# A change to a kernel

A Trainium2 kernel in raw Bass. Each change is traced through the code before it is run; then its result is given, and at the end why.

## The inputs

From the reference program:

~~~python
kernel_name = 'mk_hybrid_d1_jaxref_r8_71bbf6'
~~~

The reference program's inputs, by name, type and shape:

~~~text
L0_attn_a_in_features: float32 [8, 512, 128]
L0_attn_a_w_q: float32 [1024, 128]
L0_attn_a_w_k: float32 [1024, 128]
L0_attn_a_w_v: float32 [1024, 128]
L0_attn_a_w_o: float32 [128, 1024]
L0_attn_b_Wq: float32 [16, 128, 64]
L0_attn_b_Wk: float32 [16, 128, 64]
L0_attn_b_Wv: float32 [16, 128, 64]
L0_attn_b_Wo: float32 [1024, 128]
L0_attn_b_gamma: float32 [128]
L0_attn_b_beta: float32 [128]
L0_ffn_Win: float32 [128, 64]
L0_ffn_bin_: float32 [64]
L0_ffn_W1: float32 [64, 16]
L0_ffn_b1: float32 [64, 16]
L0_ffn_W2: float32 [64, 16]
L0_ffn_b2: float32 [64]
L0_ffn_Wout: float32 [64, 128]
L0_ffn_bout: float32 [128]
~~~

## The kernel

This version passes the check below. Parts that the changes do not touch are left out, as marked.

~~~python
from contextlib import ExitStack
import concourse.bass as bass
from concourse import mybir
F32 = mybir.dt.float32
F32R = mybir.dt.float32r
F16 = mybir.dt.float16
BF16 = mybir.dt.bfloat16
ALU = mybir.AluOpType
ACT = mybir.ActivationFunctionType
AX = mybir.AxisListType
P = 128
MASKED = -3.0e38
LN_EPS = 1e-5
LN_B_EPS = 1e-3
TINY = 1e-30
UNIT_ROWS = [(0, 1), (2,), (3,)]
NU = len(UNIT_ROWS)
SCORE_AT = {0: 0, 1: 256, 2: 0, 3: 0}
SCORE_N = {0: 256, 1: 256, 2: 384, 3: 512}
def unit_blocks(u):
    return [(i, j) for i in UNIT_ROWS[u] for j in range(i + 1)]
def hybrid_kernel(nc, x_in, a_wq, a_wk, a_wv, a_wo, b_wq, b_wk, b_wv, b_wo, gamma, beta,
                  f_win, f_bin, f_w1, f_b1, f_w2, f_b2, f_wout, f_bout, out):
    B, S, D = x_in.shape
    H, _, E = b_wq.shape
    O = a_wq.shape[0]
    M, INNER = f_w1.shape
    QB = S // P
    NT = B * QB
    OC = O // P
    HP = H // 2
    PAIRS = B * HP
    J = INNER // 2
    SLOTS = 2 * HP
    assert D == P and S == 4 * P and 2 * E == P and 2 * M == P and H * E == O
    with ExitStack() as ctx:
        def sb(name, shape, dt=F32):
            return ctx.enter_context(nc.sbuf_tensor(name, shape, dt))
        sems = {}
        def sem(name):
            if name not in sems:
                sems[name] = ctx.enter_context(nc.semaphore(name))
            return sems[name]
        def wait(eng, name, count):
            if isinstance(count, int) and count <= 0:
                return
            eng.wait_ge(sem(name), count)
        bank = [ctx.enter_context(nc.psum_tensor(f"bank{i}", [P, 512], F32)) for i in range(8)]
# ... lines 49 to 80 left out
        yt = sb("yt", [P, B * S])
        xt_hi = sb("xt_hi", [P, B * S], F32R)
        xt_lo = sb("xt_lo", [P, B * S], F32R)
# ... lines 84 to 86 left out
        def split_product(pe, dst, lhs_hi, lhs_lo, rhs_hi, rhs_lo, start=True, stop=True):
            pe.matmul(dst, lhs_hi, rhs_hi, start=start, stop=False)
            pe.matmul(dst, lhs_hi, rhs_lo, start=False, stop=False)
            return pe.matmul(dst, lhs_lo, rhs_hi, start=False, stop=stop)
        def scores(pe, dst, u, g_hi, g_lo, x_hi, x_lo, at):
            for i in UNIT_ROWS[u]:
                c, n = SCORE_AT[i], SCORE_N[i]
                split_product(pe, dst[:, c:c + n], g_hi[:, i * P:(i + 1) * P], g_lo[:, i * P:(i + 1) * P],
                              x_hi[:, bass.ds(at, n)], x_lo[:, bass.ds(at, n)], stop=False)
                last = pe.matmul(dst[:, c + i * P:c + (i + 1) * P], ident_bf[:, :], mask_bf[:, :],
                                 start=False, stop=True)
            return last
# ... lines 99 to 112 left out
        def transposes(pe, dst, src, n):
            for k in range(n):
                last = pe.transpose(dst[:, k * P:(k + 1) * P], src[:, k * P:(k + 1) * P], ident[:, :])
            return last
# ... lines 117 to 125 left out
        def prepare_loads_scalar(act):
            for dst, src in a_loads:
                act.dma_start(dst, src).then_inc(sem(LOADED_A), 16)
# ... lines 129 to 180 left out
        def prepare_scalar(act):
            act.wait_ge(sem("qk_a_ps"), 1)
            act.activation(qk_a[:, :], bank[0][:, 0:P], ACT.Copy, scale=float(O) ** -0.5).then_inc(sem("qk_a"), 1)
            act.wait_ge(sem("qk_a"), 1)
            act.copy(qk_a_hi[:, :], qk_a[:, :]).then_inc(sem("qk_a_hi"), 1)
            for k in range(2):
                act.wait_ge(sem("wqk_b_t_ps"), k + 1)
                act.copy(wq_b_t[:, 4 * k:4 * k + 4, :], bank[3 + k][:, :]).then_inc(sem("wq_b_t"), 1)
            act.wait_ge(sem(LOADED_F), ALL_F)
            act.copy(win_hi[:, :], win2[:, :, :]).then_inc(sem("win_hi"), 1)
            for k in range(4):
                act.wait_ge(sem("qk_b_ps"), k + 1)
                hs = slice(k // 2 * 8 + k % 2, k // 2 * 8 + 8, 2)
                act.activation(qk_b[:, hs, :], bank[1 + k][:, :], ACT.Copy, scale=float(E) ** -0.5)\
                    .then_inc(sem("qk_b"), 1)
                act.wait_ge(sem("qk_b"), k + 1)
                act.copy(qk_b_parts[:, hs, 0, :], qk_b[:, hs, :]).then_inc(sem("qk_b_hi"), 1)
            act.wait_ge(sem("wv_b_scaled"), 1)
            act.copy(wv_b_hi[:, :], wv_b[:, :, :]).then_inc(sem("wv_b_hi"), 1)
            act.wait_ge(sem("wo_b_scaled"), 1)
            act.copy(wo_b_parts[:, :, 0, :], wo_b[:, :, :]).then_inc(sem("wo_b_hi"), 1)
        def prepare_vector(dve):
            dve.wait_ge(sem("qk_a_hi"), 1)
# ... lines 204 to 217 left out
            dve.tensor_tensor(win_lo[:, :], win2[:, :, :].rearrange("p a m -> p (a m)"), win_hi[:, :].bitcast(F32),
                              ALU.subtract).then_inc(sem("win_lo"), 1)
            dve.wait_ge(sem("largest_all"), 1)
            dve.tensor_scalar_max(scale_up[:, :], largest_all[:, :], TINY).then_inc(sem("scale_up"), 1)
# ... lines 222 to 230 left out
            for k in range(4):
                dve.wait_ge(sem("qk_b_hi"), k + 1)
                hs = slice(k // 2 * 8 + k % 2, k // 2 * 8 + 8, 2)
                dve.tensor_tensor(qk_b_parts[:, hs, 1, :], qk_b[:, hs, :], qk_b_parts[:, hs, 0, :].bitcast(F32),
                                  ALU.subtract).then_inc(sem("qk_b_lo"), 1)
            dve.wait_ge(sem("wv_b_hi"), 1)
            dve.tensor_tensor(wv_b_lo[:, :], wv_b[:, :, :].rearrange("p h e -> p (h e)"), wv_b_hi[:, :].bitcast(F32),
                              ALU.subtract).then_inc(sem("wv_b_lo"), 1)
            dve.wait_ge(sem("wo_b_hi"), 1)
            dve.tensor_tensor(wo_b_parts[:, :, 1, :], wo_b[:, :, :], wo_b_parts[:, :, 0, :].bitcast(F32),
                              ALU.subtract).then_inc(sem("wo_b_lo"), 1)
        class Norm:
            def __init__(self, name, eps):
# ... lines 244 to 248 left out
                self.rstd = sb(f"{name}_rstd", [P, QB])
                self.y = sb(f"{name}_y", [P, QB, P])
                self.settle = sb(f"{name}_settle", [P, 2])
        def norm_statistics(dve, norm, src, n):
            for i in range(QB):
                last = dve.bn_stats(norm.stats[:, i, :], src(i))
            last.then_inc(sem(f"{norm.name}_st"), 1)
            wait(dve, f"{norm.name}_y", n)
            wait(dve, f"{norm.name}_st", n + 1)
            dve.memset(norm.settle[:, 0:1], 0.0)
            for i in range(QB):
                last = dve.bn_aggr(norm.mean_var[:, i, :], norm.stats[:, i, :])
            last.then_inc(sem(f"{norm.name}_mv"), 1)
        def norm_apply(pool, norm, src, n, free=()):
            name = norm.name
            wait(pool, f"{name}_mv", n + 1)
            pool.tensor_tensor(norm.neg_mean[:, :], norm.mean_var[:, :, 0], minus_one[:, :], ALU.mult)\
                .then_inc(sem(f"{name}_small"), 1)
            pool.tensor_tensor(norm.var_eps[:, :], norm.mean_var[:, :, 1], norm.eps[:, :], ALU.add)\
                .then_inc(sem(f"{name}_small"), 1)
            wait(pool, f"{name}_small", 3 * n + 2)
            pool.tensor_tensor(norm.rstd[:, :], norm.var_eps[:, :], rs_power[:, :], ALU.pow)\
                .then_inc(sem(f"{name}_small"), 1)
            for s, c in free:
                wait(pool, s, c)
            wait(pool, f"{name}_small", 3 * n + 3)
            pool.tensor_tensor(norm.settle[:, 1:2], minus_one[:, 0:1], minus_one[:, 0:1], ALU.mult)
            for i in range(QB):
                last = pool.tensor_scalar(norm.y[:, i, :], src(i), norm.neg_mean[:, i:i + 1], norm.rstd[:, i:i + 1],
                                          ALU.add, ALU.mult)
            last.then_inc(sem(f"{name}_y"), 1)
        ffn_norm = Norm("fn", ln_eps)
# ... lines 281 to 283 left out
        ffn_relu = sb("ffn_relu", [P, 2, S])
        ffn_g = sb("ffn_g", [P, S])
        ffn_xb = sb("ffn_xb", [P, QB, P])
        x_attn = sb("x_attn", [P, QB, P])
        x_ffn = sb("x_ffn", [P, QB, P])
        x_done = sb("x_done", [P, QB, P])
        def seq(b):
            return bass.ds(b * QB, QB)
        def ffn_project_pe(pe, bk, n, before=()):
            wait(pe, f"fn_y", n + 1)
            for s, c in before:
                wait(pe, s, c)
            transposes(pe, bk, ffn_norm.y[:, :, :].rearrange("p a d -> p (a d)"), QB)\
                .then_inc(sem("f_xt_ps"), 1)
        def ffn_s_pe(pe, bk, n):
            wait(pe, "f_xt_lo", n + 1)
            split_product(pe, bk[:, :], win_hi[:, :], win_lo[:, :], ffn_x_hi[:, :], ffn_x_lo[:, :])\
                .then_inc(sem("f_s_ps"), 1)
        def ffn_out_pe(pe, bk, n):
            wait(pe, "f_add", J * n + J)
            for i in range(QB):
                last = pe.matmul(bk[:, i * P:(i + 1) * P], ffn_g[:, i * P:(i + 1) * P], wout2[:, :],
                                 start=True, stop=True)
            last.then_inc(sem("f_o_ps"), 1)
        def ffn_xhi_act(act, bk, n):
            wait(act, "f_xt_ps", n + 1)
            wait(act, "f_s_ps", n)
            act.copy(ffn_x_hi[:, :], bk[:, :]).then_inc(sem("f_xt_hi"), 1)
        def ffn_xlo_dve(dve, bk, n):
            wait(dve, "f_xt_hi", n + 1)
            dve.tensor_tensor(ffn_x_lo[:, :], bk[:, :], ffn_x_hi[:, :].bitcast(F32), ALU.subtract)\
                .then_inc(sem("f_xt_lo"), 1)
        def ffn_s_act(act, bk, n):
            wait(act, "f_s_ps", n + 1)
            wait(act, "f_relu", J * n)
            act.activation(ffn_s[:, :], bk[:, :], ACT.Identity, bias=bin_2[:, 0:1]).then_inc(sem("f_s"), 1)
        def ffn_relu_act(act, n, j):
            if j == 0:
                wait(act, "f_s", n + 1)
            wait(act, "f_add", J * n + max(j - 1, 0))
            act.activation(ffn_relu[:, j % 2, :], ffn_s[:, :], ACT.Relu, bias=b1_2[:, j:j + 1],
                           scale=w1_2[:, j:j + 1]).then_inc(sem("f_relu"), 1)
        def ffn_add_dve(dve, n, j):
            wait(dve, "f_relu", J * n + j + 1)
            if j == 0:
                wait(dve, "f_o_ps", n)
                dve.tensor_scalar(ffn_g[:, :], ffn_relu[:, 0, :], w2_2[:, 0:1], b2_2[:, 0:1], ALU.mult, ALU.add)\
                    .then_inc(sem("f_add"), 1)
            else:
                wait(dve, "f_add", J * n + j)
                dve.scalar_tensor_tensor(out=ffn_g[:, :], in0=ffn_relu[:, j % 2, :], scalar=w2_2[:, j:j + 1],
                                         in1=ffn_g[:, :], op0=ALU.mult, op1=ALU.add)\
                    .then_inc(sem("f_add"), 1)
        def ffn_xb_pool(pool, n, x_written):
            wait(pool, "f_x2", n)
            wait(pool, *x_written)
            pool.tensor_tensor(ffn_xb[:, :, :], x_ffn[:, :, :], bout_sb[:, :].unsqueeze(1).broadcast_to([P, QB, P]), ALU.add)\
                .then_inc(sem("f_xb"), 1)
        def ffn_x_dve(dve, bk, n, free=()):
            wait(dve, "f_o_ps", n + 1)
            wait(dve, "f_xb", n + 1)
            wait(dve, "kept", 16 * n)
            for s, c in free:
                wait(dve, s, c)
            dve.tensor_tensor(x_done[:, :, :], bk[:, :].rearrange("p (a d) -> p a d", d=P), ffn_xb[:, :, :], ALU.add)\
                .then_inc(sem("f_x2"), 1)
        at_norm = Norm("at", ln_eps)
        b_norm = Norm("bn", ln_eps)
        at_x = sb("at_x", [P, S])
        at_x_hi = sb("at_x_hi", [P, S], F32R)
        at_x_lo = sb("at_x_lo", [P, S], F32R)
        at_g_hi = sb("at_g_hi", [P, S], F32R)
        at_g_lo = sb("at_g_lo", [P, S], F32R)
# ... lines 357 to 360 left out
        at_rsum = sb("at_rsum", [P, QB])
        at_scale = sb("at_scale", [P, QB])
        SC, TR, GX, UO, FB = bank[0:3], bank[3:5], bank[5], bank[6], bank[7]
        def flat(norm):
            return norm.y[:, :, :].rearrange("p a d -> p (a d)")
        def front_sync(sp, b, attn, ffn):
            if attn:
                wait(sp, "at_x2", b)
                sp.dma_start(x_attn[:, :, :], x_tiles[:, seq(b), :]).then_inc(sem("x_in"), 16)
            if ffn:
                wait(sp, "f_x2", b)
                sp.dma_start(x_sb[:, seq(b - 1), :], x_done[:, :, :]).then_inc(sem("kept"), 16)
        def front_tensor(pe, b, attn, ffn):
            n, m = b, b - 1
            if attn:
                wait(pe, "at_y", n + 1)
                wait(pe, "at_g_lo", n)
                transposes(pe, GX, flat(at_norm), QB).then_inc(sem("at_xt_ps"), 1)
            if ffn:
                ffn_project_pe(pe, FB, m, before=[("bn_xt_lo", m)])
            if attn:
                wait(pe, "at_x_lo", n + 1)
                split_product(pe, GX[:, :], qk_a_hi[:, :], qk_a_lo[:, :], at_x_hi[:, :], at_x_lo[:, :])\
                    .then_inc(sem("at_g_ps"), 1)
                wait(pe, "at_x2", n)
                for i in range(QB):
                    last = pe.matmul(UO[:, i * P:(i + 1) * P], at_x[:, i * P:(i + 1) * P], vo_a[:, :],
                                     start=True, stop=True)
                last.then_inc(sem("at_v_ps"), 1)
            if ffn:
                ffn_s_pe(pe, FB, m)
            if attn:
                wait(pe, "at_g_lo", n + 1)
                for u in range(NU):
                    wait(pe, "at_p", NU * (n - 1) + u + 1)
                    scores(pe, SC[u], u, at_g_hi, at_g_lo, at_x_hi, at_x_lo, 0).then_inc(sem("at_s"), 1)
                for u in range(NU):
                    wait(pe, "at_p", NU * n + u + 1)
                    wait(pe, "at_pt_lo", NU * n + (u - 1 if u == 2 else 0))
                    transposes(pe, TR[u % 2], prob[u], len(unit_blocks(u))).then_inc(sem("at_pt"), 1)
                wait(pe, "at_v_lo", n + 1)
                for u in range(NU):
                    wait(pe, "at_pt_lo", NU * n + u + 1)
                    weighted_values(pe, lambda i: UO[:, i * P:(i + 1) * P], u,
                                    lambda j: at_v_hi[:, j, :], lambda j: at_v_lo[:, j, :])\
                        .then_inc(sem("at_pv"), 1)
            if ffn:
                ffn_out_pe(pe, FB, m)
                wait(pe, "bn_y", m + 1)
                transposes(pe, FB, flat(b_norm), QB).then_inc(sem("bn_xt_ps"), 1)
        def front_scalar(act, b, attn, ffn):
            n, m = b, b - 1
            def relus(*js):
                if ffn:
                    for j in js:
                        ffn_relu_act(act, m, j)
            if attn:
                wait(act, "at_xt_ps", n + 1)
                wait(act, "at_v_ps", n)
                act.copy(at_x[:, :], GX[:, :]).then_inc(sem("at_x"), 1)
                wait(act, "at_s", NU * n)
                act.copy(at_x_hi[:, :], GX[:, :]).then_inc(sem("at_x_hi"), 1)
            if ffn:
                ffn_xhi_act(act, FB, m)
            if attn:
                wait(act, "at_g_ps", n + 1)
                act.copy(at_g_hi[:, :], GX[:, :]).then_inc(sem("at_g_hi"), 1)
                wait(act, "at_v_ps", n + 1)
                act.copy(at_v_hi[:, :, :], UO[:, :]).then_inc(sem("at_v_hi"), 1)
            if ffn:
                ffn_s_act(act, FB, m)
            relus(0, 1)
            for u in range(NU):
                if attn:
                    wait(act, "at_m", NU * n + u + 1)
                    if u == 0:
                        wait(act, "at_rsum", n)
                    exponentials(act, SC[u], u, at_neg_max, at_sum).then_inc(sem("at_p"), 1)
                relus(2 + u)
            for u in range(NU):
                if attn:
                    wait(act, "at_pt", NU * n + u + 1)
                    wait(act, "at_pv", NU * (n - 1) + u + 1)
                    w = len(unit_blocks(u)) * P
                    act.copy(prob_t_hi[u][:, 0:w], TR[u % 2][:, 0:w]).then_inc(sem("at_pt_hi"), 1)
                relus(5 + u)
            if ffn:
                wait(act, "bn_xt_ps", m + 1)
                act.copy(yt[:, bass.ds(m * S, S)], FB[:, :]).then_inc(sem("bn_yt"), 1)
                act.copy(xt_hi[:, bass.ds(m * S, S)], FB[:, :]).then_inc(sem("bn_xt_hi"), 1)
        def front_vector(dve, b, attn, ffn):
            n, m = b, b - 1
            def adds(*js):
                if ffn:
                    for j in js:
                        ffn_add_dve(dve, m, j)
            if ffn:
                wait(dve, "at_x2", m + 1)
                norm_statistics(dve, ffn_norm, lambda i: x_ffn[:, i, :], m)
            if attn:
                wait(dve, "x_in", 16 * (n + 1))
                norm_statistics(dve, at_norm, lambda i: x_attn[:, i, :], n)
                wait(dve, "at_x_hi", n + 1)
                dve.tensor_tensor(at_x_lo[:, :], GX[:, :], at_x_hi[:, :].bitcast(F32), ALU.subtract)\
                    .then_inc(sem("at_x_lo"), 1)
            if ffn:
                ffn_xlo_dve(dve, FB, m)
            if attn:
                wait(dve, "at_g_hi", n + 1)
                dve.tensor_tensor(at_g_lo[:, :], GX[:, :], at_g_hi[:, :].bitcast(F32), ALU.subtract)\
                    .then_inc(sem("at_g_lo"), 1)
                wait(dve, "at_v_hi", n + 1)
                dve.tensor_tensor(at_v_lo[:, :, :], UO[:, :].rearrange("p (a d) -> p a d", d=P), at_v_hi[:, :, :],
                                  ALU.subtract).then_inc(sem("at_v_lo"), 1)
            adds(0)
            for u in range(NU):
# ... lines 477 to 491 left out
                dve.tensor_scalar(at_scale[:, :], at_rsum[:, :], scale_up[:, 0:1], None, ALU.mult)\
                    .then_inc(sem("at_scale"), 1)
            adds(7)
            if ffn:
                ffn_x_dve(dve, FB, m, free=[("bn_y", m)])
            if attn:
                wait(dve, "at_scale", n + 1)
                wait(dve, "at_pv", NU * n + NU)
                wait(dve, "at_y", n + 1)
                wait(dve, "f_xb", n)
                for i in range(QB):
                    last = dve.scalar_tensor_tensor(out=x_ffn[:, i, :], in0=UO[:, i * P:(i + 1) * P],
                                                    scalar=at_scale[:, i:i + 1], in1=x_attn[:, i, :],
                                                    op0=ALU.mult, op1=ALU.add)
                last.then_inc(sem("at_x2"), 1)
            if ffn:
                wait(dve, "f_x2", m + 1)
                norm_statistics(dve, b_norm, lambda i: x_done[:, i, :], m)
                wait(dve, "bn_xt_hi", m + 1)
                dve.tensor_tensor(xt_lo[:, bass.ds(m * S, S)], FB[:, :],
                                  xt_hi[:, bass.ds(m * S, S)].bitcast(F32), ALU.subtract)\
                    .then_inc(sem("bn_xt_lo"), 1)
        def front_gpsimd(pool, b, attn, ffn):
            n, m = b, b - 1
            if ffn:
                norm_apply(pool, ffn_norm, lambda i: x_ffn[:, i, :], m, free=[("f_xt_ps", m)])
            if attn:
                norm_apply(pool, at_norm, lambda i: x_attn[:, i, :], n, free=[("at_xt_ps", n)])
            if ffn:
                ffn_xb_pool(pool, m, ("at_x2", m + 1))
                norm_apply(pool, b_norm, lambda i: x_done[:, i, :], m, free=[("bn_xt_ps", m)])
        NS = 2 * NU
        staging = ExitStack()
        def staged(name, shape):
            return staging.enter_context(nc.sbuf_tensor(name, shape, F32))
# ... lines 527 to 539 left out
        LOADED_A, LOADED_B, LOADED_F = "load_a", "load_b", "load_f"
# ... lines 541 to 559 left out
        x_tiles = x_in.rearrange("b (n p) d -> p (b n) d", p=P)
        out_tiles = out.rearrange("b (n p) d -> p (b n) d", p=P)
        ALL_A, ALL_B, ALL_F = (16 * len(v) for v in (a_loads, b_loads, f_loads))
# ... lines 563 to 574 left out
        CT, GB, MB = bank[5], bank[6], bank[7]
        VSLICES = 2 * QB
        def lagged(t, s, lag):
            return (t, s - lag) if s >= lag else (t - 1, s - lag + NS)
        def exists(t):
            return not isinstance(t, int) or t >= 0
        def x_at(t):
            return t // HP * S
        def v_slot_at(t):
            return t % SLOTS * (QB * P)
        def v_dst(buf, k):
            whole = buf[:, :].rearrange("p (s r) -> p s r", r=QB * P)
            slot = k // VSLICES % 2 * HP + k % 2 * (HP // 2)
            return whole[:, bass.ds(slot, HP // 2), bass.ds(k % VSLICES // 2 * P, P)]
        def raw(ap):
            return ap.bitcast(F32)
        def keys_sync(sp, t, h):
            sp.dma_start(raw(qk_now[h][:, :, :]), raw(qk_b_parts[:, bass.ds((2 * t + h) % H, 1), :, :]))\
                .then_inc(sem(f"qk_in{h}"), 16)
        def values_sync(sp, k):
            wait(sp, "v_ps", k)
            at = k // 2 * P
            sp.dma_start(raw(xv_now[:, 0, :]), raw(xt_hi[:, bass.ds(at, P)])).then_inc(sem("xv_in"), 16)
            sp.dma_start(raw(xv_now[:, 1, :]), raw(xt_lo[:, bass.ds(at, P)])).then_inc(sem("xv_in"), 16)
        def values_tensor(pe, k, busy):
# ... lines 600 to 604 left out
        def values_scalar(act, k):
            wait(act, "v_ps", k + 1)
            act.copy(v_dst(v_hi, k), MB[:, :].rearrange("p (s c) -> p s c", c=P)).then_inc(sem("v_hi"), 1)
        def values_vector(dve, k):
            wait(dve, "v_hi", k + 1)
            dve.tensor_tensor(v_dst(v_lo, k), MB[:, :].rearrange("p (s c) -> p s c", c=P), v_dst(v_hi, k),
                              ALU.subtract).then_inc(sem("v_lo"), 1)
        def keys_tensor(pe, t, h):
            wait(pe, f"qk_in{h}", 16 * (t + 1))
            if h == 0:
                wait(pe, "g_lo1", t)
            else:
                wait(pe, "g_lo0", t + 1)
            split_product(pe, GB[:, :], qk_now[h][:, 0, :], qk_now[h][:, 1, :],
                          xt_hi[:, bass.ds(x_at(t), S)], xt_lo[:, bass.ds(x_at(t), S)])\
                .then_inc(sem(f"g_ps{h}"), 1)
        def keys_scalar(act, t, h):
            wait(act, f"g_ps{h}", t + 1)
            act.copy(g_hi[h][:, :], GB[:, :]).then_inc(sem(f"g_hi{h}"), 1)
        def keys_vector(dve, t, h):
            wait(dve, f"g_hi{h}", t + 1)
            dve.tensor_tensor(g_lo[h][:, :], GB[:, :], g_hi[h][:, :].bitcast(F32), ALU.subtract)\
                .then_inc(sem(f"g_lo{h}"), 1)
# ... lines 628 to 675 left out
        def heads_scalar(act, t, fresh=True, vslice=True, next_pair=True):
            for s in range(NS):
# ... lines 678 to 688 left out
                if s == 4 and exists(t - 1):
                    wait(act, "ctx_t_ps", t)
                    wait(act, "y_ps", t - 1)
                    act.copy(ctx_t_hi[:, :], MB[:, :]).then_inc(sem("ctx_t_hi"), 1)
                if exists(t2) and (fresh or s < 2):
                    wait(act, f"pt{s2}", t2 + 1)
                    if exists(t5):
                        wait(act, f"pv{s5}", t5 + 1)
                    w = len(unit_blocks(s2 % NU)) * P
                    act.copy(prob_t_hi[s2 % NU][:, 0:w], TR[s2 % 2][:, 0:w]).then_inc(sem(f"pt_hi{s2}"), 1)
                if fresh:
                    wait(act, f"m{s}", t + 1)
# ... lines 701 to 704 left out
                    exponentials(act, SC[u], u, neg_max[:, h, :], sums[:, h, :]).then_inc(sem(f"p{s}"), 1)
        def heads_vector(dve, t, fresh=True, vslice=True, next_pair=True):
            for s in range(NS):
                u, h = s % NU, s // NU
# ... lines 709 to 719 left out
                if exists(t2) and (fresh or s < 2):
                    wait(dve, f"pt_hi{s2}", t2 + 1)
                    w = len(unit_blocks(s2 % NU)) * P
                    dve.tensor_tensor(prob_t_lo[s2 % NU][:, 0:w], TR[s2 % 2][:, 0:w], prob_t_hi[s2 % NU][:, 0:w],
                                      ALU.subtract).then_inc(sem(f"pt_lo{s2}"), 1)
                if s == 0 and exists(t - 2):
                    output_vector(dve, t - 2)
# ... lines 727 to 743 left out
        def output_vector(dve, t):
            wait(dve, "y_ps", t + 1)
            at = bass.ds(x_at(t), S)
            dve.tensor_tensor(yt[:, at], MB[:, :], yt[:, at], ALU.add).then_inc(sem("y_acc"), 1)
        y_norm = Norm("yn", ln_b_eps)
        y_now, y_tok, y_gb = at_x, at_norm.y, b_norm.y
        x_beta = sb("x_beta", [P, QB, P])
        YB, FK = bank[0], bank[1]
        def back_sync(sp, b, first, second):
            if first:
                wait(sp, "x_beta", b)
                wait(sp, "kept", 16 * B)
                sp.dma_start(x_attn[:, :, :], x_sb[:, seq(b), :]).then_inc(sem("x_in"), 16)
            if second:
                wait(sp, "f_x2", B + b)
                sp.dma_start(out_tiles[:, seq(b - 1), :], x_done[:, :, :]).then_inc(sem("kept"), 16)
        def back_tensor(pe, b, first, second):
            n, m = b, b - 1
            r = B + m
            if first:
                wait(pe, "y_now", n + 1)
                wait(pe, "y_tok", n)
                transposes(pe, YB, y_now, QB).then_inc(sem("y_tok_ps"), 1)
            if second:
                ffn_project_pe(pe, FK, r, before=[("f_x2", r)])
                ffn_s_pe(pe, FK, r)
                ffn_out_pe(pe, FK, r)
        def back_scalar(act, b, first, second):
            n, m = b, b - 1
            r = B + m
            if first:
                wait(act, "y_tok_ps", n)
                act.copy(y_now[:, :], yt[:, bass.ds(n * S, S)]).then_inc(sem("y_now"), 1)
                wait(act, "y_tok_ps", n + 1)
                wait(act, "yn_y", n)
                act.copy(y_tok[:, :, :], YB[:, :]).then_inc(sem("y_tok"), 1)
            if second:
                ffn_xhi_act(act, FK, r)
                ffn_s_act(act, FK, r)
                for j in range(J):
                    ffn_relu_act(act, r, j)
        def back_vector(dve, b, first, second):
            n, m = b, b - 1
            r = B + m
            if second:
                wait(dve, "y_x2", m + 1)
                norm_statistics(dve, ffn_norm, lambda i: x_ffn[:, i, :], r)
            if first:
                wait(dve, "y_tok", n + 1)
                norm_statistics(dve, y_norm, lambda i: y_tok[:, i, :], n)
            if second:
                ffn_xlo_dve(dve, FK, r)
                for j in range(J // 2):
                    ffn_add_dve(dve, r, j)
            if first:
                wait(dve, "yn_y", n + 1)
                dve.tensor_tensor(y_gb[:, :, :], y_norm.y[:, :, :],
                                  gamma_sb[:, :].unsqueeze(1).broadcast_to([P, QB, P]), ALU.mult)\
                    .then_inc(sem("y_gb"), 1)
                wait(dve, "y_gb", n + 1)
                wait(dve, "x_beta", n + 1)
                wait(dve, "f_xb", B + n)
                dve.tensor_tensor(x_ffn[:, :, :], y_gb[:, :, :], x_beta[:, :, :], ALU.add).then_inc(sem("y_x2"), 1)
            if second:
                for j in range(J // 2, J):
                    ffn_add_dve(dve, r, j)
                ffn_x_dve(dve, FK, r)
        def back_gpsimd(pool, b, first, second):
            n, m = b, b - 1
            r = B + m
            if second:
                norm_apply(pool, ffn_norm, lambda i: x_ffn[:, i, :], r, free=[("f_xt_ps", r)])
            if first:
                wait(pool, "y_x2", n)
                wait(pool, "x_in", 16 * (B + n + 1))
                pool.tensor_tensor(x_beta[:, :, :], x_attn[:, :, :], beta_sb[:, :].unsqueeze(1).broadcast_to([P, QB, P]),
                                   ALU.add).then_inc(sem("x_beta"), 1)
                norm_apply(pool, y_norm, lambda i: y_tok[:, i, :], n, free=[("y_gb", n)])
            if second:
                ffn_xb_pool(pool, r, ("y_x2", m + 1))
        block = ctx.enter_context(nc.Block())
        def over_sequences(eng, body):
            body(eng, 0, True, False)
            with eng.Fori(1, B) as b:
                body(eng, b, True, True)
            body(eng, B, False, True)
        def over_pairs(eng, body):
            body(eng, 0)
            body(eng, 1)
            with eng.Fori(2, PAIRS - HP) as t:
                body(eng, t)
            with eng.Fori(PAIRS - HP, PAIRS - 1) as t:
                body(eng, t, vslice=False)
            body(eng, PAIRS - 1, vslice=False, next_pair=False)
        @block.sync
        def _(sp):
            prepare_loads_sync(sp)
            sp.wait_ge(sem("qk_b_lo"), 4)
            for h in range(2):
                keys_sync(sp, 0, h)
            sp.wait_ge(sem("wo_b_lo"), 1)
            over_sequences(sp, front_sync)
            wait(sp, "bn_xt_lo", B)
            with sp.Fori(0, VSLICES) as k:
                values_sync(sp, k)
            def body(sp, t, vslice=True, next_pair=True):
                if vslice:
                    values_sync(sp, t + VSLICES)
                if next_pair:
                    for h in range(2):
                        wait(sp, f"g_ps{h}", t + 1)
                        keys_sync(sp, t + 1, h)
                wait(sp, "y_ps", t)
                sp.dma_start(raw(wo_now[:, :, :]), raw(wo_b_parts[:, bass.ds(t % HP, 1), :, :]))\
                    .then_inc(sem("wo_in"), 16)
            over_pairs(sp, body)
            over_sequences(sp, back_sync)
            sp.wait_ge(sem("kept"), 16 * 2 * B)
        @block.gpsimd
        def _(pool):
            prepare_gpsimd(pool)
            pool.wait_ge(sem(LOADED_F), ALL_F)
            over_sequences(pool, front_gpsimd)
            over_sequences(pool, back_gpsimd)
        @block.tensor
        def _(pe):
            prepare_tensor(pe)
            pe.wait_ge(sem("qk_a_lo"), 1)
            pe.wait_ge(sem("vo_a"), 1)
            pe.wait_ge(sem("win_lo"), 1)
            pe.wait_ge(sem("qk_b_hi"), 4)
            over_sequences(pe, front_tensor)
            pe.wait_ge(sem("wv_b_lo"), 1)
            pe.wait_ge(sem("bn_xt_lo"), B)
            with pe.Fori(0, VSLICES) as k:
                values_tensor(pe, k, ("v_lo", k))
            keys_tensor(pe, 0, 0)
            over_pairs(pe, heads_tensor)
            heads_tensor(pe, PAIRS, fresh=False, vslice=False, next_pair=False)
            over_sequences(pe, back_tensor)
        @block.scalar
        def _(act):
            prepare_loads_scalar(act)
            prepare_scalar(act)
            over_sequences(act, front_scalar)
            with act.Fori(0, VSLICES) as k:
                values_scalar(act, k)
            keys_scalar(act, 0, 0)
            over_pairs(act, heads_scalar)
            heads_scalar(act, PAIRS, fresh=False, vslice=False, next_pair=False)
            act.wait_ge(sem("y_acc"), PAIRS)
            over_sequences(act, back_scalar)
        @block.vector
        def _(dve):
            prepare_vector(dve)
            over_sequences(dve, front_vector)
            with dve.Fori(0, VSLICES) as k:
                values_vector(dve, k)
            keys_vector(dve, 0, 0)
            over_pairs(dve, heads_vector)
            heads_vector(dve, PAIRS, fresh=False, vslice=False, next_pair=False)
            output_vector(dve, PAIRS - 1)
            over_sequences(dve, back_vector)
_INS = ['L0_attn_a_in_features', 'L0_attn_a_w_q', 'L0_attn_a_w_k', 'L0_attn_a_w_v', 'L0_attn_a_w_o',
        'L0_attn_b_Wq', 'L0_attn_b_Wk', 'L0_attn_b_Wv', 'L0_attn_b_Wo', 'L0_attn_b_gamma', 'L0_attn_b_beta',
        'L0_ffn_Win', 'L0_ffn_bin_', 'L0_ffn_W1', 'L0_ffn_b1', 'L0_ffn_W2', 'L0_ffn_b2', 'L0_ffn_Wout',
        'L0_ffn_bout']
def kernel(**inputs):
# ... lines 912 to 916 left out
    for name in _INS:
        a = np.ascontiguousarray(inputs[name])
        arrays[f"in_{name}"] = a
        args.append(nc.dram_tensor(f"in_{name}", a.shape, mybir.dt.from_np(a.dtype), kind="ExternalInput").ap())
    shape = inputs[_INS[0]].shape
    args.append(nc.dram_tensor("out_x", shape, F32, kind="ExternalOutput").ap())
# ... lines 923 to 926 left out
~~~

## The check

Each version is built for the chip and then run in the instruction-level simulator with its race detector on. The run must end, and the outputs must be finite and agree with the reference within bounds. A version can fail by a data race, a semaphore race, a deadlock, NaN or inf, wrong values, a read of memory that it has not written, or a refusal by the build. The simulator fills memory that was never written with NaN and refuses most reads of bytes that still belong to an earlier tile.

## Change 1, to the kernel above

~~~diff
--- before.py
+++ after.py
@@ -249,6 +249,8 @@
                 self.rstd = sb(f"{name}_rstd", [P, QB])
                 self.y = sb(f"{name}_y", [P, QB, P])
                 self.settle = sb(f"{name}_settle", [P, 2])
+            def tokens(self):
+                return self.y[:, :, :].rearrange("p a d -> p (a d)")
         def norm_statistics(dve, norm, src, n):
             for i in range(QB):
                 last = dve.bn_stats(norm.stats[:, i, :], src(i))
@@ -284,6 +286,7 @@
         ffn_relu = sb("ffn_relu", [P, 2, S])
         ffn_g = sb("ffn_g", [P, S])
         ffn_xb = sb("ffn_xb", [P, QB, P])
+        x_next = sb("x_next", [P, QB, P])
         x_attn = sb("x_attn", [P, QB, P])
         x_ffn = sb("x_ffn", [P, QB, P])
         x_done = sb("x_done", [P, QB, P])
@@ -293,7 +296,7 @@
             wait(pe, f"fn_y", n + 1)
             for s, c in before:
                 wait(pe, s, c)
-            transposes(pe, bk, ffn_norm.y[:, :, :].rearrange("p a d -> p (a d)"), QB)\
+            transposes(pe, bk, ffn_norm.tokens(), QB)\
                 .then_inc(sem("f_xt_ps"), 1)
         def ffn_s_pe(pe, bk, n):
             wait(pe, "f_xt_lo", n + 1)
@@ -361,39 +364,50 @@
         at_rsum = sb("at_rsum", [P, QB])
         at_scale = sb("at_scale", [P, QB])
         SC, TR, GX, UO, FB = bank[0:3], bank[3:5], bank[5], bank[6], bank[7]
-        def flat(norm):
-            return norm.y[:, :, :].rearrange("p a d -> p (a d)")
-        def front_sync(sp, b, attn, ffn):
-            if attn:
+        def holds(step, first, last):
+            return not isinstance(step, int) or first <= step <= last
+        def front_sync(sp, b):
+            if holds(b, -2, B - 3):
+                wait(sp, "at_y", b + 2)
+                sp.dma_start(x_next[:, :, :], x_tiles[:, seq(b + 2), :]).then_inc(sem("x_next_in"), 16)
+            if holds(b, 0, B - 1):
                 wait(sp, "at_x2", b)
                 sp.dma_start(x_attn[:, :, :], x_tiles[:, seq(b), :]).then_inc(sem("x_in"), 16)
-            if ffn:
+            if holds(b, 1, B):
                 wait(sp, "f_x2", b)
                 sp.dma_start(x_sb[:, seq(b - 1), :], x_done[:, :, :]).then_inc(sem("kept"), 16)
-        def front_tensor(pe, b, attn, ffn):
+        def front_tensor(pe, b):
+            attn, ffn, done = holds(b, 0, B - 1), holds(b, 1, B), holds(b, 2, B + 1)
             n, m = b, b - 1
             if attn:
                 wait(pe, "at_y", n + 1)
-                wait(pe, "at_g_lo", n)
-                transposes(pe, GX, flat(at_norm), QB).then_inc(sem("at_xt_ps"), 1)
+                wait(pe, "bn_xt_lo", n - 2)
+                transposes(pe, GX, at_norm.tokens(), QB).then_inc(sem("at_xt_ps"), 1)
             if ffn:
-                ffn_project_pe(pe, FB, m, before=[("bn_xt_lo", m)])
+                ffn_project_pe(pe, FB, m, before=[("f_x2", m)])
             if attn:
                 wait(pe, "at_x_lo", n + 1)
                 split_product(pe, GX[:, :], qk_a_hi[:, :], qk_a_lo[:, :], at_x_hi[:, :], at_x_lo[:, :])\
                     .then_inc(sem("at_g_ps"), 1)
+            if ffn:
+                ffn_s_pe(pe, FB, m)
+            if attn:
+                wait(pe, "at_x", n + 1)
                 wait(pe, "at_x2", n)
                 for i in range(QB):
                     last = pe.matmul(UO[:, i * P:(i + 1) * P], at_x[:, i * P:(i + 1) * P], vo_a[:, :],
                                      start=True, stop=True)
                 last.then_inc(sem("at_v_ps"), 1)
-            if ffn:
-                ffn_s_pe(pe, FB, m)
-            if attn:
                 wait(pe, "at_g_lo", n + 1)
                 for u in range(NU):
                     wait(pe, "at_p", NU * (n - 1) + u + 1)
                     scores(pe, SC[u], u, at_g_hi, at_g_lo, at_x_hi, at_x_lo, 0).then_inc(sem("at_s"), 1)
+            if done:
+                wait(pe, "bn_y", b - 1)
+                if isinstance(b, int):
+                    wait(pe, "at_g_lo", min(b + 1, B))
+                transposes(pe, GX, b_norm.tokens(), QB).then_inc(sem("bn_xt_ps"), 1)
+            if attn:
                 for u in range(NU):
                     wait(pe, "at_p", NU * n + u + 1)
                     wait(pe, "at_pt_lo", NU * n + (u - 1 if u == 2 else 0))
@@ -406,9 +420,8 @@
                         .then_inc(sem("at_pv"), 1)
             if ffn:
                 ffn_out_pe(pe, FB, m)
-                wait(pe, "bn_y", m + 1)
-                transposes(pe, FB, flat(b_norm), QB).then_inc(sem("bn_xt_ps"), 1)
-        def front_scalar(act, b, attn, ffn):
+        def front_scalar(act, b):
+            attn, ffn, done = holds(b, 0, B - 1), holds(b, 1, B), holds(b, 2, B + 1)
             n, m = b, b - 1
             def relus(*js):
                 if ffn:
@@ -416,19 +429,20 @@
                         ffn_relu_act(act, m, j)
             if attn:
                 wait(act, "at_xt_ps", n + 1)
-                wait(act, "at_v_ps", n)
-                act.copy(at_x[:, :], GX[:, :]).then_inc(sem("at_x"), 1)
                 wait(act, "at_s", NU * n)
                 act.copy(at_x_hi[:, :], GX[:, :]).then_inc(sem("at_x_hi"), 1)
             if ffn:
                 ffn_xhi_act(act, FB, m)
             if attn:
+                wait(act, "at_v_ps", n)
+                act.copy(at_x[:, :], GX[:, :]).then_inc(sem("at_x"), 1)
                 wait(act, "at_g_ps", n + 1)
                 act.copy(at_g_hi[:, :], GX[:, :]).then_inc(sem("at_g_hi"), 1)
+            if ffn:
+                ffn_s_act(act, FB, m)
+            if attn:
                 wait(act, "at_v_ps", n + 1)
                 act.copy(at_v_hi[:, :, :], UO[:, :]).then_inc(sem("at_v_hi"), 1)
-            if ffn:
-                ffn_s_act(act, FB, m)
             relus(0, 1)
             for u in range(NU):
                 if attn:
@@ -444,27 +458,27 @@
                     w = len(unit_blocks(u)) * P
                     act.copy(prob_t_hi[u][:, 0:w], TR[u % 2][:, 0:w]).then_inc(sem("at_pt_hi"), 1)
                 relus(5 + u)
-            if ffn:
-                wait(act, "bn_xt_ps", m + 1)
-                act.copy(yt[:, bass.ds(m * S, S)], FB[:, :]).then_inc(sem("bn_yt"), 1)
-                act.copy(xt_hi[:, bass.ds(m * S, S)], FB[:, :]).then_inc(sem("bn_xt_hi"), 1)
-        def front_vector(dve, b, attn, ffn):
+            if done:
+                k = b - 2
+                wait(act, "bn_xt_ps", k + 1)
+                act.copy(xt_hi[:, bass.ds(k * S, S)], GX[:, :]).then_inc(sem("bn_xt_hi"), 1)
+                act.copy(yt[:, bass.ds(k * S, S)], GX[:, :]).then_inc(sem("bn_yt"), 1)
+        def front_vector(dve, b):
+            norm, attn, ffn, done = (holds(b, -1, B - 2), holds(b, 0, B - 1), holds(b, 1, B), holds(b, 2, B + 1))
             n, m = b, b - 1
             def adds(*js):
                 if ffn:
                     for j in js:
                         ffn_add_dve(dve, m, j)
-            if ffn:
-                wait(dve, "at_x2", m + 1)
-                norm_statistics(dve, ffn_norm, lambda i: x_ffn[:, i, :], m)
-            if attn:
-                wait(dve, "x_in", 16 * (n + 1))
-                norm_statistics(dve, at_norm, lambda i: x_attn[:, i, :], n)
+            if attn:
                 wait(dve, "at_x_hi", n + 1)
                 dve.tensor_tensor(at_x_lo[:, :], GX[:, :], at_x_hi[:, :].bitcast(F32), ALU.subtract)\
                     .then_inc(sem("at_x_lo"), 1)
             if ffn:
                 ffn_xlo_dve(dve, FB, m)
+            if norm:
+                wait(dve, "x_next_in", 16 * (n + 2))
+                norm_statistics(dve, at_norm, lambda i: x_next[:, i, :], n + 1)
             if attn:
                 wait(dve, "at_g_hi", n + 1)
                 dve.tensor_tensor(at_g_lo[:, :], GX[:, :], at_g_hi[:, :].bitcast(F32), ALU.subtract)\
@@ -492,33 +506,38 @@
                 dve.tensor_scalar(at_scale[:, :], at_rsum[:, :], scale_up[:, 0:1], None, ALU.mult)\
                     .then_inc(sem("at_scale"), 1)
             adds(7)
-            if ffn:
-                ffn_x_dve(dve, FB, m, free=[("bn_y", m)])
             if attn:
                 wait(dve, "at_scale", n + 1)
                 wait(dve, "at_pv", NU * n + NU)
-                wait(dve, "at_y", n + 1)
+                wait(dve, "x_in", 16 * (n + 1))
                 wait(dve, "f_xb", n)
                 for i in range(QB):
                     last = dve.scalar_tensor_tensor(out=x_ffn[:, i, :], in0=UO[:, i * P:(i + 1) * P],
                                                     scalar=at_scale[:, i:i + 1], in1=x_attn[:, i, :],
                                                     op0=ALU.mult, op1=ALU.add)
                 last.then_inc(sem("at_x2"), 1)
+                wait(dve, "at_x2", n + 1)
+                norm_statistics(dve, ffn_norm, lambda i: x_ffn[:, i, :], n)
+            if done:
+                k = b - 2
+                wait(dve, "bn_xt_hi", k + 1)
+                dve.tensor_tensor(xt_lo[:, bass.ds(k * S, S)], GX[:, :],
+                                  xt_hi[:, bass.ds(k * S, S)].bitcast(F32), ALU.subtract)\
+                    .then_inc(sem("bn_xt_lo"), 1)
             if ffn:
+                ffn_x_dve(dve, FB, m, free=[("bn_y", m)])
                 wait(dve, "f_x2", m + 1)
                 norm_statistics(dve, b_norm, lambda i: x_done[:, i, :], m)
-                wait(dve, "bn_xt_hi", m + 1)
-                dve.tensor_tensor(xt_lo[:, bass.ds(m * S, S)], FB[:, :],
-                                  xt_hi[:, bass.ds(m * S, S)].bitcast(F32), ALU.subtract)\
-                    .then_inc(sem("bn_xt_lo"), 1)
-        def front_gpsimd(pool, b, attn, ffn):
+        def front_gpsimd(pool, b):
+            norm, attn, ffn = holds(b, -1, B - 2), holds(b, 0, B - 1), holds(b, 1, B)
             n, m = b, b - 1
-            if ffn:
-                norm_apply(pool, ffn_norm, lambda i: x_ffn[:, i, :], m, free=[("f_xt_ps", m)])
-            if attn:
-                norm_apply(pool, at_norm, lambda i: x_attn[:, i, :], n, free=[("at_xt_ps", n)])
+            if norm:
+                norm_apply(pool, at_norm, lambda i: x_next[:, i, :], n + 1, free=[("at_xt_ps", n + 1)])
             if ffn:
                 ffn_xb_pool(pool, m, ("at_x2", m + 1))
+            if attn:
+                norm_apply(pool, ffn_norm, lambda i: x_ffn[:, i, :], n, free=[("f_xt_ps", n)])
+            if ffn:
                 norm_apply(pool, b_norm, lambda i: x_done[:, i, :], m, free=[("bn_xt_ps", m)])
         NS = 2 * NU
         staging = ExitStack()
@@ -749,84 +768,90 @@
         y_now, y_tok, y_gb = at_x, at_norm.y, b_norm.y
         x_beta = sb("x_beta", [P, QB, P])
         YB, FK = bank[0], bank[1]
-        def back_sync(sp, b, first, second):
-            if first:
+        def back_sync(sp, b):
+            if holds(b, 0, B - 1):
                 wait(sp, "x_beta", b)
                 wait(sp, "kept", 16 * B)
                 sp.dma_start(x_attn[:, :, :], x_sb[:, seq(b), :]).then_inc(sem("x_in"), 16)
-            if second:
-                wait(sp, "f_x2", B + b)
-                sp.dma_start(out_tiles[:, seq(b - 1), :], x_done[:, :, :]).then_inc(sem("kept"), 16)
-        def back_tensor(pe, b, first, second):
-            n, m = b, b - 1
-            r = B + m
-            if first:
-                wait(pe, "y_now", n + 1)
-                wait(pe, "y_tok", n)
+            if holds(b, 2, B + 1):
+                wait(sp, "f_x2", B + b - 1)
+                sp.dma_start(out_tiles[:, seq(b - 2), :], x_done[:, :, :]).then_inc(sem("kept"), 16)
+        def back_tensor(pe, b):
+            r = B + b - 2
+            if holds(b, 2, B + 1):
+                ffn_project_pe(pe, FK, r, before=[("f_x2", r)])
+            if holds(b, 0, B - 1):
+                wait(pe, "y_now", b + 1)
+                wait(pe, "y_tok", b)
                 transposes(pe, YB, y_now, QB).then_inc(sem("y_tok_ps"), 1)
-            if second:
-                ffn_project_pe(pe, FK, r, before=[("f_x2", r)])
+            if holds(b, 2, B + 1):
                 ffn_s_pe(pe, FK, r)
                 ffn_out_pe(pe, FK, r)
-        def back_scalar(act, b, first, second):
-            n, m = b, b - 1
-            r = B + m
-            if first:
-                wait(act, "y_tok_ps", n)
-                act.copy(y_now[:, :], yt[:, bass.ds(n * S, S)]).then_inc(sem("y_now"), 1)
-                wait(act, "y_tok_ps", n + 1)
-                wait(act, "yn_y", n)
+        def back_scalar(act, b):
+            r = B + b - 2
+            if holds(b, 2, B + 1):
+                ffn_xhi_act(act, FK, r)
+            if holds(b, 0, B - 1):
+                wait(act, "y_tok_ps", b + 1)
+                wait(act, "yn_y", b)
                 act.copy(y_tok[:, :, :], YB[:, :]).then_inc(sem("y_tok"), 1)
-            if second:
-                ffn_xhi_act(act, FK, r)
+            if holds(b, 2, B + 1):
                 ffn_s_act(act, FK, r)
                 for j in range(J):
                     ffn_relu_act(act, r, j)
-        def back_vector(dve, b, first, second):
-            n, m = b, b - 1
-            r = B + m
-            if second:
-                wait(dve, "y_x2", m + 1)
-                norm_statistics(dve, ffn_norm, lambda i: x_ffn[:, i, :], r)
-            if first:
-                wait(dve, "y_tok", n + 1)
-                norm_statistics(dve, y_norm, lambda i: y_tok[:, i, :], n)
-            if second:
-                ffn_xlo_dve(dve, FK, r)
-                for j in range(J // 2):
-                    ffn_add_dve(dve, r, j)
-            if first:
-                wait(dve, "yn_y", n + 1)
+            if holds(b, 0, B - 2):
+                y_now_scalar(act, b + 1)
+        def y_now_scalar(act, b):
+            wait(act, "y_tok_ps", b)
+            act.copy(y_now[:, :], yt[:, bass.ds(b * S, S)]).then_inc(sem("y_now"), 1)
+        def back_vector(dve, b):
+            r = B + b - 2
+            if holds(b, 1, B):
+                wait(dve, "yn_y", b)
                 dve.tensor_tensor(y_gb[:, :, :], y_norm.y[:, :, :],
                                   gamma_sb[:, :].unsqueeze(1).broadcast_to([P, QB, P]), ALU.mult)\
                     .then_inc(sem("y_gb"), 1)
-                wait(dve, "y_gb", n + 1)
-                wait(dve, "x_beta", n + 1)
-                wait(dve, "f_xb", B + n)
+            if holds(b, 2, B + 1):
+                ffn_xlo_dve(dve, FK, r)
+            if holds(b, 0, B - 1):
+                wait(dve, "y_tok", b + 1)
+                norm_statistics(dve, y_norm, lambda i: y_tok[:, i, :], b)
+            if holds(b, 1, B):
+                wait(dve, "y_gb", b)
+                wait(dve, "x_beta", b)
+                wait(dve, "f_xb", B + b - 1)
                 dve.tensor_tensor(x_ffn[:, :, :], y_gb[:, :, :], x_beta[:, :, :], ALU.add).then_inc(sem("y_x2"), 1)
-            if second:
-                for j in range(J // 2, J):
+                wait(dve, "y_x2", b)
+                norm_statistics(dve, ffn_norm, lambda i: x_ffn[:, i, :], r + 1)
+            if holds(b, 2, B + 1):
+                for j in range(J):
                     ffn_add_dve(dve, r, j)
                 ffn_x_dve(dve, FK, r)
-        def back_gpsimd(pool, b, first, second):
-            n, m = b, b - 1
-            r = B + m
-            if second:
-                norm_apply(pool, ffn_norm, lambda i: x_ffn[:, i, :], r, free=[("f_xt_ps", r)])
-            if first:
-                wait(pool, "y_x2", n)
-                wait(pool, "x_in", 16 * (B + n + 1))
+        def back_gpsimd(pool, b):
+            r = B + b - 2
+            if holds(b, 0, B - 1):
+                norm_apply(pool, y_norm, lambda i: y_tok[:, i, :], b, free=[("y_gb", b)])
+            if holds(b, 1, B):
+                norm_apply(pool, ffn_norm, lambda i: x_ffn[:, i, :], r + 1, free=[("f_xt_ps", r + 1)])
+            if holds(b, 0, B - 1):
+                wait(pool, "y_x2", b)
+                wait(pool, "x_in", 16 * (B + b + 1))
                 pool.tensor_tensor(x_beta[:, :, :], x_attn[:, :, :], beta_sb[:, :].unsqueeze(1).broadcast_to([P, QB, P]),
                                    ALU.add).then_inc(sem("x_beta"), 1)
-                norm_apply(pool, y_norm, lambda i: y_tok[:, i, :], n, free=[("y_gb", n)])
-            if second:
-                ffn_xb_pool(pool, r, ("y_x2", m + 1))
+            if holds(b, 1, B):
+                ffn_xb_pool(pool, r + 1, ("y_x2", b))
         block = ctx.enter_context(nc.Block())
-        def over_sequences(eng, body):
-            body(eng, 0, True, False)
-            with eng.Fori(1, B) as b:
-                body(eng, b, True, True)
-            body(eng, B, False, True)
+        def over_steps(eng, body, first, loop, last):
+            for b in range(first, loop[0]):
+                body(eng, b)
+            with eng.Fori(*loop) as b:
+                body(eng, b)
+            for b in range(loop[1], last + 1):
+                body(eng, b)
+        def over_front(eng, body):
+            over_steps(eng, body, -1, (3, B - 1), B + 1)
+        def over_back(eng, body):
+            over_steps(eng, body, 0, (2, B - 1), B + 1)
         def over_pairs(eng, body):
             body(eng, 0)
             body(eng, 1)
@@ -842,7 +867,7 @@
             for h in range(2):
                 keys_sync(sp, 0, h)
             sp.wait_ge(sem("wo_b_lo"), 1)
-            over_sequences(sp, front_sync)
+            over_steps(sp, front_sync, -2, (3, B - 2), B + 1)
             wait(sp, "bn_xt_lo", B)
             with sp.Fori(0, VSLICES) as k:
                 values_sync(sp, k)
@@ -857,14 +882,14 @@
                 sp.dma_start(raw(wo_now[:, :, :]), raw(wo_b_parts[:, bass.ds(t % HP, 1), :, :]))\
                     .then_inc(sem("wo_in"), 16)
             over_pairs(sp, body)
-            over_sequences(sp, back_sync)
+            over_back(sp, back_sync)
             sp.wait_ge(sem("kept"), 16 * 2 * B)
         @block.gpsimd
         def _(pool):
             prepare_gpsimd(pool)
             pool.wait_ge(sem(LOADED_F), ALL_F)
-            over_sequences(pool, front_gpsimd)
-            over_sequences(pool, back_gpsimd)
+            over_front(pool, front_gpsimd)
+            over_back(pool, back_gpsimd)
         @block.tensor
         def _(pe):
             prepare_tensor(pe)
@@ -872,7 +897,7 @@
             pe.wait_ge(sem("vo_a"), 1)
             pe.wait_ge(sem("win_lo"), 1)
             pe.wait_ge(sem("qk_b_hi"), 4)
-            over_sequences(pe, front_tensor)
+            over_front(pe, front_tensor)
             pe.wait_ge(sem("wv_b_lo"), 1)
             pe.wait_ge(sem("bn_xt_lo"), B)
             with pe.Fori(0, VSLICES) as k:
@@ -880,30 +905,31 @@
             keys_tensor(pe, 0, 0)
             over_pairs(pe, heads_tensor)
             heads_tensor(pe, PAIRS, fresh=False, vslice=False, next_pair=False)
-            over_sequences(pe, back_tensor)
+            over_back(pe, back_tensor)
         @block.scalar
         def _(act):
             prepare_loads_scalar(act)
             prepare_scalar(act)
-            over_sequences(act, front_scalar)
+            over_front(act, front_scalar)
             with act.Fori(0, VSLICES) as k:
                 values_scalar(act, k)
             keys_scalar(act, 0, 0)
             over_pairs(act, heads_scalar)
             heads_scalar(act, PAIRS, fresh=False, vslice=False, next_pair=False)
             act.wait_ge(sem("y_acc"), PAIRS)
-            over_sequences(act, back_scalar)
+            y_now_scalar(act, 0)
+            over_back(act, back_scalar)
         @block.vector
         def _(dve):
             prepare_vector(dve)
-            over_sequences(dve, front_vector)
+            over_front(dve, front_vector)
             with dve.Fori(0, VSLICES) as k:
                 values_vector(dve, k)
             keys_vector(dve, 0, 0)
             over_pairs(dve, heads_vector)
             heads_vector(dve, PAIRS, fresh=False, vslice=False, next_pair=False)
             output_vector(dve, PAIRS - 1)
-            over_sequences(dve, back_vector)
+            over_back(dve, back_vector)
 _INS = ['L0_attn_a_in_features', 'L0_attn_a_w_q', 'L0_attn_a_w_k', 'L0_attn_a_w_v', 'L0_attn_a_w_o',
         'L0_attn_b_Wq', 'L0_attn_b_Wk', 'L0_attn_b_Wv', 'L0_attn_b_Wo', 'L0_attn_b_gamma', 'L0_attn_b_beta',
         'L0_ffn_Win', 'L0_ffn_bin_', 'L0_ffn_W1', 'L0_ffn_b1', 'L0_ffn_W2', 'L0_ffn_b2', 'L0_ffn_Wout',
~~~

### Trace

1. The hunks, in order.
   - `Norm.tokens()` replaces `flat`.
   - A new SBUF tensor `x_next` is added.
   - `front_sync` loads `x_next` two steps ahead (`x_next_in`).
   - `front_tensor`: GX transposes wait `bn_xt_lo` n-2, FB's `before` becomes `f_x2`, and `ffn_s_pe` moves up. The UO matmuls gain `wait(pe, "at_x", n + 1)`, and the `bn_xt_ps` transposes move from FB to GX one step later.
   - `front_scalar`: the `at_x` copy moves after `at_x_hi` and after `ffn_xhi_act`. The `yt` copy moves after `xt_hi`, and both now read GX.
   - `front_vector`: `at_norm` runs a step ahead from `x_next`, `ffn_norm` runs in its own step, and `xt_lo` reads GX.
   - `front_gpsimd` is reordered to match.
   - The back phase is re-pipelined, with `y_now_scalar` split off.
   - The drivers become `over_steps`.

2. Loop coverage. `over_front` runs ints -1, 0, 1, 2, then `Fori(3, B - 1)`, then B-1 to B+1. Sync runs -2 to 2, then `Fori(3, B - 2)`, then B-2 to B+1. In a loop `holds` returns True; every step from 3 to B-2 is inside all the ranges used by the compute engines, and 3 to B-3 inside those of sync. B is 8 by the printed shape of `L0_attn_a_in_features`; with it each step runs once.

3. Does `x_next` have a writer before its first read, and is it overwritten early? Sync step -2 loads sequence 0 (`at_y` 0 skips the wait). Vector step -1 waits `x_next_in` 16 and takes statistics with n+1 = 0; GpSimd step -1 applies norm 0, so `at_y` = 1. Sync step -1 waits `at_y` 1 and loads sequence 1. In a middle step b=5 the load of sequence 7 waits `at_y` 7, meaning sequence 6 is fully applied, and the vector statistics came before it. The last load is b = B-3, sequence B-1. Only one load is in flight at each threshold. This closes.

4. Can the front deadlock? GpSimd step b needs `at_mv` b+2, which vector step b gives after `at_x_lo` and `ffn_xlo_dve`. These need `fn_y` b, given by GpSimd step b-1. `ffn_xb_pool` m needs `at_x2` b, from vector step b-1. Vector's x_ffn write waits `f_xb` n, which GpSimd gives in step b before the ffn norm that needs `fn_mv`. `bn_y` b-1 at PE step b comes from GpSimd step b-1. No cycle appears.

5. GX at the start of a step, sequence n=0. The accesses printed are:
   - PE: `transposes(pe, GX, at_norm.tokens(), QB).then_inc(sem("at_xt_ps"), 1)`.
   - Scalar: waits `at_xt_ps` 1, then `act.copy(at_x_hi[:, :], GX[:, :])` raising `at_x_hi` to 1. At b=0 there is no ffn, so the next instruction is `act.copy(at_x[:, :], GX[:, :]).then_inc(sem("at_x"), 1)`.
   - Vector: waits `at_x_hi` 1, reads GX for `at_x_lo`, raises `at_x_lo` to 1.
   - PE: `wait(pe, "at_x_lo", n + 1)`, then `split_product(pe, GX[:, :], qk_a_hi...)`, which writes all of GX.

6. Does anything order the scalar `at_x` read of GX before the PE's `split_product` write? `at_x_lo` = 1 implies `at_x_hi` = 1 and the vector subtract. It does not imply the `at_x` copy, which is issued after `at_x_hi` on the scalar queue. The PE's only wait on `at_x` is the new `wait(pe, "at_x", n + 1)`, placed after the split product, in front of the UO matmuls. In the old text `at_x` was copied before `at_x_hi`, so `at_x_hi` stood for both reads. The move took that cover away. This does not close.

7. Is a hidden order present at a later step, say b=5? Before `split_product` the PE waits `at_y` 6, `bn_xt_lo` 3, `fn_y` 5, `f_x2` 4 and `at_x_lo` 6. None is raised by or after the scalar's `at_x` of step 5. The scalar even runs `ffn_xhi_act` between `at_x_hi` and `at_x`, needing `f_xt_ps` 5. So the copy may still be waiting while the vector has finished `at_x_lo` and the PE starts writing G into GX. Then `at_x` would take columns of the wrong matrix. The pair is unordered at every attention step, b=0 first.

8. The same placement also sets scalar `at_x` beside vector `at_x_lo`, both reading GX with nothing between them. The Trainium skill's PSUM page says that ScalarE and VectorE on one bank and quadrant at once raise a collision, reads against reads included. That is a second unordered pair on bank 5 in the same step.

9. The tail of a step. Scalar copies `xt_hi` from GX, then `yt` from GX. Vector waits `bn_xt_hi` and reads GX for `xt_lo`, beside the `yt` copy. PE in the next attention step waits `bn_xt_lo` n-2 and writes GX. At n=3, `bn_xt_lo` = 1 follows `xt_hi` of k=0, but not `yt` of k=0. No printed PE wait on `bn_yt` precedes that write, so the same shape recurs from step 3 on. At steps B and B+1 the wait `bn_y` b-1 follows vector's previous `xt_lo` in queue order, yet again not `yt`.

10. Other banks. FB is written by `ffn_project_pe` after `f_x2` m, which follows the last FB reader, `ffn_x_dve`. UO is rewritten after `at_x2` n, whose vector read also follows `at_v_lo`. Both close on those lines.

11. The back phase. `y_now` for b+1 waits `y_tok_ps` b+1, so YB's transposes have read it. YB is rewritten only after `y_tok` b. x_ffn is rewritten after `f_xb` B+b-1, in GpSimd order behind the ffn norm's read. The x_done store of step b waits `f_x2` B+b-1, the count after r+1 entries. These close.

12. Build. `x_next` adds 4·128·4 = 2048 bytes a partition, a small growth, and the moved operands keep their engines and shapes. `norm` as a bool inside `front_vector` does not shadow `norm_statistics`.

13. Weighing. The unordered `at_x` read against `split_product` on bank 5 is met first, in step 0, and is unordered whatever the schedule; the `yt` pair comes later. Wrong values could follow from it, but the detector would meet the unordered accesses first. The forecast is a data race.

Verdict before the run: it fails with a data race (chance of passing: 4 in 100).

### Result

The version failed with a data race.

~~~text
PsumBankConflict: PSUM bank conflict (core 0): DVE READ(bank5) and the earlier Activation READ(bank5) both use PSUM bank 5, partitions 0-31, and nothing orders them: the earlier instruction is Activation instruction #21 and engine DVE is only synchronized with Activation instructions through #20.
Prior Instruction I-2540 : ACT TensorCopy out=[dt.float32@at_x_set:[[512, 128], [1, 512]]] in=[dt.float32@bank5_set:[[512, 128], [1, 512]]]  update:S[at_x]++1
Current Instruction I-3348 : DVE TensorTensor wait:S[at_x_hi]>=1 out=[dt.float32r@at_x_lo_set:[[512, 128], [1, 512]]] in=[dt.float32@bank5_set:[[512, 128], [1, 512]], dt.float32@at_x_hi_set:[[512, 128], [1, 512]]] op=AluOpType.subtract  update:S[at_x_lo]++1
~~~

## Trying a fix

Step 8 found it: Activation #21 is the `at_x` copy; DVE's `at_x_hi` wait covers only #20, so both read bank5. Steps 6 and 9 name sibling pairs. Repair: `at_x` after `at_x_lo`, PE's `at_x` wait before `split_product`, and `xt_lo` after `bn_yt`.

~~~diff
--- before.py
+++ after.py
@@ -388,4 +388,5 @@
             if attn:
                 wait(pe, "at_x_lo", n + 1)
+                wait(pe, "at_x", n + 1)
                 split_product(pe, GX[:, :], qk_a_hi[:, :], qk_a_lo[:, :], at_x_hi[:, :], at_x_lo[:, :])\
                     .then_inc(sem("at_g_ps"), 1)
@@ -393,5 +394,4 @@
                 ffn_s_pe(pe, FB, m)
             if attn:
-                wait(pe, "at_x", n + 1)
                 wait(pe, "at_x2", n)
                 for i in range(QB):
@@ -436,4 +436,5 @@
             if attn:
                 wait(act, "at_v_ps", n)
+                wait(act, "at_x_lo", n + 1)
                 act.copy(at_x[:, :], GX[:, :]).then_inc(sem("at_x"), 1)
                 wait(act, "at_g_ps", n + 1)
@@ -521,5 +522,5 @@
             if done:
                 k = b - 2
-                wait(dve, "bn_xt_hi", k + 1)
+                wait(dve, "bn_yt", k + 1)
                 dve.tensor_tensor(xt_lo[:, bass.ds(k * S, S)], GX[:, :],
                                   xt_hi[:, bass.ds(k * S, S)].bitcast(F32), ALU.subtract)\
~~~

GX is now read by `at_x_hi`, `at_x_lo`, `at_x` in turn, then overwritten. At the tail `bn_yt` follows both scalar copies, so `bn_xt_lo` covers them for the PE. The new waits make no cycle: `at_x_lo` needs only `at_x_hi`, and `ffn_xhi_act` needs a transpose that the PE issues before its `at_x` wait. The risk left is a second unordered pair in the re-pipelined back phase or in left-out lines. Chance of passing: 85 in 100.

The patched version passed the check.

The run confirms the patched version in the simulator; it was not run on a chip. The patch cures the fault and keeps the `at_x` copy behind `at_x_hi` and `ffn_xhi_act`. It gives up the overlap of the `at_x` copy with `at_x_lo`, and of the `yt` copy with `xt_lo`. PE's `at_x_lo` wait is now implied by `at_x`. The `bn_yt` hunk was not tested alone, so its need is unproven by a run.

## Why change 1 failed

The deciding rule is in the Trainium skill's PSUM page: two engines may not use one bank and quadrant at once, reads against reads included. Before the change `at_x` was copied before `at_x_hi`, and `yt` before `xt_hi`. ScalarE's queue is strict FIFO, so one semaphore stood for both reads. A chip could be harmed where the two reads overlap in time: the page measures such reads raising `PSUM_COLLISION`, mostly with wrong data.

The trace in hindsight. The forecast was right. It rested on the pair of step 6; step 8 names the reported pair.

Step 13 is false: "read against `split_product` on bank 5 is met first". The message reports Activation's read against DVE's read.

Step 9 is false for step B: "yet again not `yt`". There `ffn_s_pe` waits `f_xt_lo` B, which follows `f_xt_hi` B, issued on ScalarE after the `yt` of step B-1. The claim holds for step B+1.

The result settles the pair of step 8. The `split_product` pair of step 6 and the `yt` pairs of step 9 were not run alone. The patched version has none of them: `at_x` waits for `at_x_lo`, the PE waits for `at_x` before `split_product`, and `xt_lo` waits for `bn_yt`.

To carry over. When a change moves a PSUM read behind the increment that another engine waits on, check every reader and writer of that bank and quadrant which relied on that semaphore, a reader on another engine included.
